# A change to a kernel

A Trainium2 kernel in raw Bass. Each change is traced through the code before it is run; then its result is given, and at the end why.

## The inputs

From the reference program:

~~~python
kernel_name = 'mk_metaformer_d1_conv_nchw128_r2_715e45'
~~~

The reference program's inputs, by name, type and shape:

~~~text
x: float32 [8, 64, 96, 96]
L0_conv_qkv_w: float32 [96, 32]
L0_conv_lepe_w: float32 [32, 1, 3, 3]
L0_conv_bias_table: float32 [49, 8]
L0_ffn_router_w: float32 [64, 8]
L0_ffn_router_b: float32 [8]
L0_ffn_expert_w: float32 [8, 64, 64]
L0_ffn_expert_b: float32 [8, 64]
~~~

## The kernel

This version passes the check below. Parts that the changes do not touch are left out, as marked.

~~~python
from contextlib import ExitStack
import numpy as np
import concourse.bass as bass
from concourse import mybir
FP32 = mybir.dt.float32
BF16 = mybir.dt.bfloat16
ALU = mybir.AluOpType
ACT = mybir.ActivationFunctionType
AX = mybir.AxisListType
B, C, H, W = 8, 64, 96, 96
CH = C // 2
HEADS, HD = 8, 4
SP = 4
TOK = SP * SP
E = 8
ROLL = 2
STRIPS = H // SP
SPX = SP * W
WIN = W // SP
UW = 8
UNITS = WIN // UW
# ... lines 22 to 41 stand in the diff
DEPTH = LAG["tile_out"]
HEAD = -(-DEPTH // PERIOD) * PERIOD
# ... lines 44 to 49 stand in the diff
    def _item(self, lag, span, total):
        at = self.n - LAG[lag]
        if self.turn is None and not 0 <= at // span < total:
            return None
        k = at // span
        return (k if self.turn is None else self.turn * (PERIOD // span) + k), k
    def unit(self, lag):
        return self._item(lag, 1, N_UNIT)
    def strip(self, lag):
        return self._item(lag, UNITS, N_STRIP) if (self.n - LAG[lag]) % UNITS == 0 else None
    def in_strip(self, lag):
        got = self._item(lag, UNITS, N_STRIP)
        return got and (*got, (self.n - LAG[lag]) % UNITS)
    def tile(self, lag):
        return self._item(lag, TSLOT, N_TILE) if (self.n - LAG[lag]) % TSLOT == 0 else None
    def in_tile(self, lag):
        got = self._item(lag, TSLOT, N_TILE)
        return got and (*got, (self.n - LAG[lag]) % TSLOT)
    def image(self, r, per_image):
        return r // per_image if self.turn is None else self.turn + r // per_image
    def later(self, residue, least):
        assert self.turn is None or residue >= least
        return residue >= least
def strips_to(s, count):
    return min(count, N_STRIP) if s.turn is None else count
def tiles_to(s, count):
    return min(count, N_TILE) if s.turn is None else count
# ... lines 77 to 87 left out
def _constants():
# ... lines 89 to 92 left out
    parts = {
# ... lines 94 to 98 left out
        "rank": np.tile(E - np.arange(E), (128, 1)),
# ... lines 100 to 102 left out
    return {name: a.astype(np.float32) for name, a in parts.items()}
def _place(parts):
    at, cols = {}, 0
    for name, a in parts.items():
        at[name] = (cols, a.shape[1])
        cols += a.shape[1]
# ... lines 109 to 117 stand in the diff
    t = np.zeros((128, TABLE_COLS), np.float32)
    def put(name, rows, col, value):
        at, n = TABLE_AT[name]
        t[:, at:at + n][rows, col] = value
    for name, a in CONSTS.items():
        put(name, slice(0, 128), slice(0, a.shape[1]), a)
    for g in range(4):
        roll, half = g // 2, g % 2
        rows = slice(g * CH, (g + 1) * CH)
        for h in range(HD):
            for m in range(HEADS):
                a, b, y = m // 4, m // 2 % 2, m % 2
# ... lines 130 to 140 stand in the diff
                for m in range(4):
                    for j in range(TOK):
# ... lines 143 to 154 stand in the diff
    ctx = ExitStack()
    with ctx:
        def sb(name, shape, dt=FP32):
            return ctx.enter_context(nc.sbuf_tensor(name, shape, dt))
        def sem(name):
            return ctx.enter_context(nc.semaphore(name))
        def sems(name):
            return [sem(name + "0"), sem(name + "1")]
        z = nc.dram_tensor("z", [B, 128, H * W], FP32, kind="Internal").ap()
        xn = nc.dram_tensor("xn", [B, C, H, W], FP32, kind="Internal").ap()
        gate_rows = nc.dram_tensor("gate_rows", [2, GE, SPX], FP32, kind="Internal").ap()
        table = sb("table", [128, TABLE_COLS])
# ... lines 167 to 177 stand in the diff
        v_sb = sb("v_sb", [128, 2, SPX])
        vt = sb("vt", [128, 2, 8, WIN // 2, 4])
        qx = sb("qx", [128, 2, WIN, 2, TOK])
        kx = sb("kx", [128, 2, 4, SPX])
        vx = sb("vx", [128, 2, 32, 2, WIN // 2 * 4])
        prob = sb("prob", [128, 4, UK])
# ... lines 184 to 193 stand in the diff
        z2t = sb("z2t", [128, 2, SPX])
        y = sb("y", [128, 4, SPX])
        yn = sb("yn", [128, 2, SPX])
        ysq = sb("ysq", [128, SPX])
        yrstd = sb("yrstd", [128, SPX])
        logitT = sb("logitT", [GE, SPX])
# ... lines 200 to 226 stand in the diff
        fln_made, frstd_made, yn_made = sem("fln_made"), sem("frstd_made"), sem("yn_made")
        logitT_made, logitT_saved, logit_made = sem("logitT_made"), sem("logitT_saved"), sem("logit_made")
        logit_saved, gap_made, gap_exp, gate_step = (
            sem("logit_saved"), sem("gap_made"), sem("gap_exp"), sem("gate_step"))
        yn_paired = sems("yn_paired")
        gates_made, gateT_made, gateT_saved = sem("gates_made"), sem("gateT_made"), sem("gateT_saved")
        gate_stored, gate_spread = sems("gate_stored"), [sem(f"gate_spread{p}") for p in range(PAIRS)]
        gx_made, expert_made, y_out_made = sem("gx_made"), sem("expert_made"), sem("y_out_made")
        passed = sem("passed")
        def wait_alone(eng, signal, count):
            eng.wait_ge(signal, count)
            eng.sem_inc(passed, 1)
        def windows(rows):
# ... lines 240 to 253 stand in the diff
        block = ctx.enter_context(nc.Block())
        @block.sync
        def _(sp):
            sp.dma_start(table[:, :], tables).then_inc(table_loaded, 16)
            x_flat, xt_flat = x.rearrange("b c r w -> b c (r w)"), x_tile.rearrange("b c r w -> b c (r w)")
            xn_flat = xn.rearrange("b c r w -> b c (r w)")
# ... lines 260 to 267 left out
            def slot(s):
                ahead = s.n + 5
                if ahead % TSLOT == 0 and (s.turn is not None or ahead // TSLOT < N_TILE):
                    r = ahead // TSLOT
                    k = r if s.turn is None else s.turn * IMT + r
                    if r % IMT == 2:
                        wait_alone(sp, xn_stored[r % 2], k // 2 * 32)
                    load_x(r, s.image(r, IMT))
                if ti := s.tile("store_xn"):
                    k, r = ti
                    wait_alone(sp, xn_made, k + 1)
                    im = bass.ds(s.image(r, IMT), 1)
                    for half in range(2):
                        at = (r % IMT * (2 * SP) + half * SP) * W
                        sp.dma_start(xn_flat[im][:, :, at:at + SPX].rearrange("b c n -> c (b n)"),
                                     xa[half * C:(half + 1) * C, r % 2, :]).then_inc(xn_stored[r % 2], 16)
                if ti := s.tile("load_strips"):
                    k, r = ti
                    if r % IMT == 0:
                        wait_alone(sp, xn_stored[r % 2], (k // 2 + 1) * 32)
                    if r % IMT < IMT - 1:
                        wait_alone(sp, xn_stored[(r + 1) % 2], ((k + 1) // 2 + 1) * 32)
                    if s.later(r, 2):
                        wait_alone(sp, k_made, (k - 1) * 2)
                    im, ring, t = bass.ds(s.image(r, IMT), 1), r % 2, r % IMT
                    def put(rows, at, src_c, row, n):
                        sp.dma_start(xs[rows, 2 * ring:2 * ring + 2, :].rearrange("p a n -> p (a n)")[:, at * W:(at + n) * W],
                                     xn_flat[im][:, src_c, row * W:(row + n) * W]
                                     .rearrange("b c n -> c (b n)")).then_inc(xs_loaded[ring], 16)
                    put(slice(0, C), 0, slice(0, C), t * (2 * SP), 2 * SP)
                    for c_to, c_from, nch in ((0, ROLL, C - ROLL), (C - ROLL, 0, ROLL)):
                        rows, src = slice(C + c_to, C + c_to + nch), slice(c_from, c_from + nch)
                        put(rows, 0, src, t * (2 * SP) + ROLL, 2 * SP - ROLL)
                        put(rows, 2 * SP - ROLL, src, (t * (2 * SP) + 2 * SP) % H, ROLL)
                if st := s.strip("store_z"):
                    k, r = st
                    wait_alone(sp, fin_made, k + 1)
# ... lines 305 to 310 stand in the diff
                        last = min(2 * k + 4, N_STRIP)
                        counts = [(last + 1) // 2, last // 2]
                    else:
                        counts = [k + 2, k + 2]
                    for p in range(2):
                        wait_alone(sp, z_stored[p], counts[p] * 16)
                    if s.later(r, 2):
                        wait_alone(sp, y_made, k - 1)
                    t = (r + 1) % IMT
                    im = bass.ds(s.image(r, IMT), 1)
# ... lines 321 to 325 left out
                    def put_z(dst, half, roll, c_to, c_from, n, at, row, rows):
                        part = half * C + c_to * TOK
# ... lines 328 to 336 left out
                    put_rolled(0, 0, (t * (2 * SP) + H - ROLL) % H, ROLL)
                    put_rolled(0, ROLL, t * (2 * SP), SP - ROLL)
                    put_rolled(1, 0, t * (2 * SP) + SP - ROLL, SP)
                if ti := s.tile("store_gates"):
                    k, r = ti
                    wait_alone(sp, gateT_saved, k + 1)
# ... lines 343 to 349 stand in the diff
                        wait_alone(sp, gate_stored[r % 2], (k // 2 + 1) * 16)
                    if s.later(r, 1):
                        wait_alone(sp, gx_made, (k - 1) * PAIRS + p + 1)
                    by_expert = gate_rows[r % 2].rearrange("(f p e) n -> e p f n", f=2, e=2)
                    for odd in range(2):
                        sp.dma_start(gate_wide[odd * C:(odd + 1) * C, p, :, :],
                                     by_expert[odd, p].unsqueeze(0).broadcast_to([C, 2, SPX]))\
                            .then_inc(gate_spread[p], 16)
                if ti := s.tile("tile_out"):
                    k, r = ti
                    wait_alone(sp, y_out_made, k + 1)
                    t = (r + 1) % IMT
                    im = bass.ds(s.image(r, IMT), 1)
# ... lines 363 to 367 left out
            for p in range(2):
                sp.wait_ge(out_stored[p], N_TILE // 2 * 32)
        @block.gpsimd
        def _(pool):
            G = nc.gpsimd
            G.memset(kx[:, :, :, :].rearrange("p a c n -> p (a c n)"), 0.0).then_inc(spread_cleared, 1)
            G.memset(vx[:, :, :, :, :].rearrange("p a c b n -> p (a c b n)"), 0.0).then_inc(spread_cleared, 1)
            pool.wait_ge(spread_cleared, N_SPREAD_CLEARED)
            def slot(s):
# ... lines 377 to 385 left out
                if st := s.strip("spread_v"):
# ... lines 387 to 390 left out
                    for g in range(4):
                        for x in range(2):
                            for odd in range(2):
                                to, at = g * CH + x * TOK, g * CH + odd * TOK
                                col = g // 2 * 16 + g % 2 * 2 + x
# ... lines 396 to 398 left out
                if ti := s.tile("pair_yn"):
                    k, r = ti
                    wait_alone(pool, yn_made, k + 1)
                    if s.later(r, 2):
                        wait_alone(pool, gx_made, (k - 1) * PAIRS)
                    for half in range(2):
# ... lines 405 to 422 stand in the diff
                ex = s.in_tile("experts")
                def expert(place):
                    p = ex and EXPERT_AT.get((ex[2], place))
# ... lines 426 to 429 left out
                    for half in range(2):
                        last = MM(bank_f[half * C:(half + 1) * C, 0:SPX], const("experts")[:, p * C:(p + 1) * C], gx[:, p % 2, half, :],
                                  start=False, stop=(p == PAIRS - 1), skip_group_check=True)
                    last.then_inc(expert_made, 1)
                if u := s.unit("score"):
                    n, r = u
                    k, kr, j = s.in_strip("score")
                    if j == 0:
                        pe.wait_ge(k_spread[kr % 2], (k // 2 + 1) * (K_DMAS * 16))
                        pe.wait_ge(q_saved, (k + 1) * 2)
                    wait_alone(pe, bias_placed, n + 1)
                    for w in range(UW):
                        win = j * UW + w
                        for g in range(4):
                            at = slice(g * CH, g * CH + CH)
                            last = MM(bank_s[r % 2][at, w * KEYS:(w + 1) * KEYS],
                                      qx[at, kr % 2, win, :, :].rearrange("p a i -> p (a i)"),
                                      kx[at, kr % 2, :, win * TOK:(win + 1) * TOK],
                                      start=False, stop=(w == UW - 1), skip_group_check=True)
                    last.then_inc(score_made, 1)
# ... lines 450 to 459 stand in the diff
                    pe.wait_ge(sq_made, k + 1)
                    if s.later(r, 2):
                        pe.wait_ge(k_saved, 2 * k - 3)
                    MM(bank_p[1][:, 0:SPX], const("mean"), sq[:, r % 2, :], start=True, stop=True).then_inc(var_made, 1)
                if st := s.strip("value"):
                    k, r = st
                    pe.wait_ge(xs_loaded[r // 2 % 2], (k // 4 + 1) * (XS_DMAS * 16))
                    if r % 2:
                        pe.wait_ge(sq_made, tiles_to(s, (k - 1) // 2 + 3))
# ... lines 469 to 482 stand in the diff
                        q_last = MM(bank_p[0][at, 0:SPX], wq[at, at], xs[at, r % 4, :], start=True, stop=True)
                        k_last = MM(bank_p[1][to, 0:SPX], wk[at, at], xs[at, r % 4, :], start=True, stop=True)
                    q_last.then_inc(q_made, 1)
                    k_last.then_inc(k_made, 1)
                expert(1)
                if ti := s.tile("logits"):
                    k, r = ti
                    if s.later(r, 1):
# ... lines 491 to 499 stand in the diff
                    pe.wait_ge(probT_made, n + 1)
# ... lines 501 to 507 stand in the diff
                        for c in range(4):
                            ba = c % 2 * 2 + c // 2
                            last = MM(bank_o[32 * c:32 * c + 32, at * TOK:(at + 1) * TOK],
                                      vx[:, kr % 2, :, at % 2, at // 2 * 4 + ba],
                                      probT[:, kr % 2, at, ba * TOK:(ba + 1) * TOK], start=True, stop=True)
                    if j == UNITS - 1:
                        for c in range(4):
                            ba = c % 2 * 2 + c // 2
                            last = MM(bank_d[32 * c:32 * c + 32, 0:SPX], const("ones"),
                                      probT[:, kr % 2, :, ba * TOK:(ba + 1) * TOK], start=True, stop=True)
                    last.then_inc(pv_made, 1)
                if ti := s.tile("centre"):
# ... lines 520 to 523 left out
                    MM(bank_p[0][:, 0:SPX], const("centre"), xa[:, r % 2, :], start=True, stop=True).then_inc(xc_made, 1)
                if ti := s.tile("tile_sum"):
                    k, r = ti
                    pe.wait_ge(y_made, k + 1)
                    pe.wait_ge(k_saved, strips_to(s, 2 * k + 10))
                    MM(bank_p[1][:, 0:SPX], const("centre"), y[:, r % 4, :], start=True, stop=True).then_inc(fc_made, 1)
                if ti := s.tile("tile_variance"):
                    k, r = ti
                    pe.wait_ge(fsq_made, k + 1)
                    pe.wait_ge(q_saved, strips_to(s, 2 * k + 10) * 2)
                    MM(bank_p[0][:, 0:SPX], const("mean"), ysq[:, :], start=True, stop=True).then_inc(fvar_made, 1)
# ... lines 535 to 541 stand in the diff
                    k, r = ti
# ... lines 543 to 549 stand in the diff
            S = nc.scalar
            S.preload_act_table_set("natural_log_exp_and_others")
            act.wait_ge(table_loaded, 16)
            act.wait_ge(banks_written, 2)
# ... lines 554 to 560 stand in the diff
                    S.activation(gate_vec[:, 2, :], gate_vec[:, 2, :], ACT.Exp).then_inc(gap_exp, 1)
                if st := s.strip("divide"):
# ... lines 563 to 569 stand in the diff
                if ti := s.tile("turn_gates"):
                    k, r = ti
# ... lines 572 to 578 stand in the diff
                    S.activation(rstd[:, r % 2, :], bank_p[1][:, 0:SPX], ACT.Ln, bias=const("eps1")).then_inc(ln_made, 1)
                    act.wait_ge(ln_made, k + 1)
                    S.activation(rstd[:, r % 2, :], rstd[:, r % 2, :], ACT.Exp, scale=-0.5).then_inc(rstd_made, 1)
                if st := s.strip("value"):
                    k, r = st
                    act.wait_ge(v_made, k + 1)
# ... lines 585 to 593 stand in the diff
                    S.activation(prob[:, r % 4, :], prob[:, r % 4, :], ACT.Exp).then_inc(exp_made, 1)
                if u := s.unit("place_bias"):
                    n, r = u
                    if s.later(r, 2):
                        act.wait_ge(shifted, n - 1)
                    S.activation(bank_s[r % 2][:, :], bias_tile[:, :, :].rearrange("p n k -> p (n k)"),
                                 ACT.Copy).then_inc(bias_placed, 1)
                if st := s.strip("query_key"):
# ... lines 602 to 605 left out
                    for a in range(2):
                        S.activation(qx[:, r % 2, :, a, :].rearrange("p n (r w) -> p n r w", w=SP),
                                     windows(bank_p[0][:, 0:SPX]), ACT.Copy,
                                     scale=const("mask_q")[:, a:a + 1]).then_inc(q_saved, 1)
                if st := s.strip("query_key"):
# ... lines 611 to 614 left out
                    S.activation(by_window(k_sb[:, r % 2, :]), windows(bank_p[1][:, 0:SPX]),
                                 ACT.Copy).then_inc(k_saved, 1)
                if ti := s.tile("centre"):
                    k, r = ti
# ... lines 619 to 633 stand in the diff
                    if s.later(r, 2):
                        act.wait_ge(yn_paired[r % 2], k // 2 * 64)
                    S.activation(yn[:, r % 2, :], bank_p[1][:, 0:SPX], ACT.Copy).then_inc(fc_saved, 1)
                    S.activation(ysq[:, :], bank_p[1][:, 0:SPX], ACT.Square).then_inc(fsq_made, 1)
                if ti := s.tile("tile_variance"):
                    k, r = ti
                    act.wait_ge(fvar_made, k + 1)
                    S.activation(yrstd[:, :], bank_p[0][:, 0:SPX], ACT.Ln, bias=const("eps2")).then_inc(fln_made, 1)
                    act.wait_ge(fln_made, k + 1)
                    S.activation(yrstd[:, :], yrstd[:, :], ACT.Exp, scale=-0.5).then_inc(frstd_made, 1)
                if ti := s.tile("router"):
                    k, r = ti
                    act.wait_ge(logitT_made, k + 1)
                    S.activation(logitT[:, :], bank_p[1][0:GE, 0:SPX], ACT.Identity,
                                 bias=const("router_bias", GE)).then_inc(logitT_saved, 1)
            pipeline(act, slot)
# ... lines 650 to 657 stand in the diff
            def wide(vec):
                return vec.unsqueeze(2).broadcast_to([128, GT, E])
            rank = const("rank").unsqueeze(1).broadcast_to([128, GT, E])
            one1, one2, tmp, rest2, gates = (gate_tmp[:, k, :] for k in range(5))
            best1, best2, gap, vec, total, inv = (gate_vec[:, k, :] for k in range(6))
            GATE_SPLIT, GATE_STEPS = 12, 17
            def gate_step_of(s, k, r, at):
                if at == 0:
                    dve.wait_ge(logit_saved, k + 1)
                elif at == GATE_SPLIT:
                    dve.wait_ge(gap_exp, k + 1)
                else:
                    dve.wait_ge(gate_step, k * (GATE_STEPS - 2) + (at if at < GATE_SPLIT else at - 1))
                if at == 14 and s.later(r, 1):
                    dve.wait_ge(gateT_made, k)
# ... lines 673 to 698 left out
                done.then_inc(gap_made if at == 11 else gates_made if at == 16 else gate_step, 1)
            def slot(s):
                working = s.in_tile("gates")
# ... lines 702 to 706 left out
                def gate_product(place):
# ... lines 708 to 712 left out
                    if p == 0:
                        dve.wait_ge(yn_paired[r % 2], (k // 2 + 1) * 64)
                    if r * PAIRS + p >= 2:
# ... lines 716 to 732 stand in the diff
                    dve.wait_ge(score_made, n + 1)
                    V.tensor_reduce(row_max[:, r % 2, :], per_row(bank_s[r % 2][:, :]), AX.X, ALU.max).then_inc(max_made, 1)
                gate_work((0, 1), (0, 0))
# ... lines 736 to 742 left out
                if yt := s.tile("tile_out"):
                    k, r = yt
                    dve.wait_ge(expert_made, (k + 1) * PAIRS)
                    if s.later(r, 2):
                        dve.wait_ge(out_stored[r % 2], k // 2 * 32)
                    V.tensor_tensor(y_out[:, r % 2, :], bank_f[:, 0:SPX], y[:, r % 4, :], ALU.add).then_inc(y_out_made, 1)
# ... lines 749 to 755 stand in the diff
                    dve.wait_ge(v_copied, k + 1)
                    if s.later(r, 2):
                        dve.wait_ge(v_spread[r % 2], k // 2 * (V_DMAS * 16))
                    V.transpose(vt[:, r % 2, :, :, :].rearrange("p q n k -> p n q k"), v_sb[:, r % 2, :]).then_inc(vt_made, 1)
                if yt := s.tile("y_first"):
                    k, r = yt
# ... lines 762 to 768 stand in the diff
                    V.tensor_tensor(yn[:, r % 2, :], yn[:, r % 2, :], yrstd[:, :], ALU.mult).then_inc(yn_made, 1)
# ... lines 770 to 794 stand in the diff
                    k, kr, j = s.in_strip("turn_p")
                    dve.wait_ge(exp_made, n + 1)
                    if j == 0 and s.later(kr, 2):
                        dve.wait_ge(pv_made, (k - 1) * UNITS)
# ... lines 799 to 806 stand in the diff
                    V.tensor_tensor(xa[:, r % 2, :], xa[:, r % 2, :], rstd[:, r % 2, :], ALU.mult).then_inc(xn_made, 1)
                gate_work((10, 12), (0, 0))
            pipeline(dve, slot)
def kernel(**inputs):
# ... lines 811 to 815 left out
    order = tile_channels()
# ... lines 817 to 831 left out
~~~

## The check

Each version is built for the chip and then run in the instruction-level simulator with its race detector on. The run must end, and the outputs must be finite and agree with the reference within bounds. A version can fail by a data race, a semaphore race, a deadlock, NaN or inf, wrong values, a read of memory that it has not written, or a refusal by the build. The simulator fills memory that was never written with NaN and refuses most reads of bytes that still belong to an earlier tile.

## Change 1, to the kernel above

~~~diff
--- before.py
+++ after.py
@@ -22,20 +22,17 @@
 UPX = UW * TOK
 KEYS = 4 * TOK
 UK = UW * KEYS
-PADW = W + 2
 TSLOT = 2 * UNITS
 TBLK = SPX // 128
 GE = 2 * E
 N_UNIT, N_STRIP, N_TILE = B * STRIPS * UNITS, B * STRIPS, B * STRIPS // 2
 IMT = STRIPS // 2
 LN1_EPS, LN2_EPS = 1e-6, 1e-5
-POOL_TAPS = 3
 LAG = dict(
     centre=0, variance=1, store_xn=2, load_strips=9, value=11, query_key=12,
     spread_k=13, turn_v=14, place_bias=15, spread_v=17, score=16, shift=17,
     turn_p=19, product=20, divide=23,
-    tap_products=15, pool_taps=16, taps=19, add_taps=24,
-    store_z=24, load_tile=33, y_first=37, y_second=38, tile_sum=39, tile_variance=40, router=41, logits=42,
+    store_z=24, load_halo=29, load_tile=33, conv=34, y_first=37, y_second=38, y_third=38, tile_sum=39, tile_variance=40, router=41, logits=42,
     take_logits=43, gates=45, gap_exp=46, turn_gates=47, pair_yn=47, store_gates=48, spread_gates=49,
     expert_bias=52, products=53, experts=54, tile_out=56)
 PERIOD = STRIPS * UNITS
@@ -44,6 +41,17 @@
 PAIRS = E // 2
 PRODUCT_AT = {(0, 1): 0, (1, 0): 1, (1, 1): 2, (2, 0): 3}
 EXPERT_AT = {(0, 0): 0, (1, 0): 1, (1, 1): 2, (2, 0): 3}
+SIDES = (0, -1, 1)
+HALO = 2 * SP + 2
+BOTH, ROLLED, PLAIN = 0, 1, 2
+def conv_rows(t, half):
+    rows = [[(0, SP, BOTH)], [(0, SP, BOTH)]]
+    if t == 0 and half == 0:
+        rows = [[(0, 1, ROLLED), (1, 2, BOTH), (2, 3, PLAIN), (3, 4, BOTH)],
+                [(0, 1, BOTH), (1, 2, PLAIN), (2, 4, BOTH)]]
+    if t == IMT - 1 and half == 1:
+        rows[1] = [(0, SP - 1, BOTH), (SP - 1, SP, ROLLED)]
+    return rows
 class Slot:
     def __init__(self, number, turn=None):
         self.n, self.turn = number, turn
@@ -109,9 +117,11 @@
     return at, cols
 CONSTS = _constants()
 TABLE_AT, TABLE_COLS = _place({**CONSTS, "wq": CONSTS["ident"], "wk": CONSTS["ident"], "wv": CONSTS["ident"],
-                               "wo": CONSTS["ident"], "taps": np.zeros((128, 9)), "bias": np.zeros((128, KEYS)),
+                               "bias": np.zeros((128, KEYS)),
                                "router": np.zeros((128, GE)), "router_bias": np.zeros((128, 1)),
-                               "experts": np.zeros((128, E // 2 * C)), "expert_bias": np.zeros((128, 128))})
+                               "experts": np.zeros((128, E // 2 * C)), "expert_bias": np.zeros((128, TBLK * 128)),
+                               "v_plain": np.zeros((128, C)), "v_rolled": np.zeros((128, C)),
+                               "taps_plain": np.zeros((128, 6 * C)), "taps_rolled": np.zeros((128, 6 * C))})
 def tile_channels():
     return [half * CH + h * HEADS + c * 2 + y for c in range(4) for h in range(HD) for half in range(2) for y in range(2)]
 def lay_tables(qkv_w, lepe_w, bias_table, router_w, router_b, expert_w, expert_b):
@@ -130,11 +140,7 @@
                 for part, name in ((0, "wq"), (1, "wk")):
                     put(name, rows, g * CH + a * 16 + h * 4 + m % 4, qkv_w[part * CH + h * HEADS + m])
                 here = (h - 1) % HD if roll and a and b else h
-                one = qkv_w[2 * CH + here * HEADS + m]
-                put("wv", rows, g * CH + h * 8 + y * 4 + b * 2 + a, one)
-                at = (a * 2 + b) * CH + roll * 16 + h * 4 + half * 2 + y
-                put("wo", rows, at, one)
-                put("taps", at, slice(0, 9), lepe_w[here * HEADS + m].reshape(9))
+                put("wv", rows, g * CH + h * 8 + y * 4 + b * 2 + a, qkv_w[2 * CH + here * HEADS + m])
     for g in range(4):
         for a in range(2):
             for i in range(TOK):
@@ -143,12 +149,28 @@
                         dr, dw = i // SP - j // SP + SP - 1, i % SP - j % SP + SP - 1
                         put("bias", g * CH + a * TOK + i, m * TOK + j, bias_table[dr * (2 * SP - 1) + dw, a * 4 + m])
     order = tile_channels()
+    for col, channel in enumerate(order):
+        half, o = channel // CH, channel % CH
+        for roll, name in ((0, "plain"), (ROLL, "rolled")):
+            own = (o - roll) % CH
+            for i in range(CH):
+                for copy in range(2):
+                    put("v_" + name, copy * C + (half * CH + i + roll) % C, col, qkv_w[2 * CH + own, i])
+            taps = lepe_w[own].reshape(3, 3)
+            for side in range(3):
+                dw = SIDES[side] + 1
+                put("taps_" + name, slice(0, C), side * C + col, taps[0, dw])
+                put("taps_" + name, slice(C, 128), side * C + col, taps[1, dw])
+                put("taps_" + name, slice(0, C), (3 + side) * C + col, taps[2, dw])
     for half in range(2):
         rows = slice(half * C, (half + 1) * C)
         put("router", rows, slice(half * E, (half + 1) * E), router_w[order])
         for p in range(E // 2):
             put("experts", rows, slice(p * C, (p + 1) * C), expert_w[2 * p + half][np.ix_(order, order)])
-        put("expert_bias", slice(half * E, (half + 1) * E), slice(half * C, (half + 1) * C), expert_b[:, order])
+        for blk in range(TBLK):
+            at = blk * GE + half * E
+            put("expert_bias", slice(at, at + E), slice(blk * 128 + half * C, blk * 128 + (half + 1) * C),
+                expert_b[:, order])
         put("router_bias", slice(half * E, (half + 1) * E), 0, router_b)
     return t
 def metaformer_block(nc, x, x_tile, tables, out):
@@ -167,11 +189,13 @@
         def const(name, rows=128):
             at, n = TABLE_AT[name]
             return table[0:rows, at:at + n]
-        wq, wk, wv, wo, lepe_taps = const("wq"), const("wk"), const("wv"), const("wo"), const("taps")
+        wq, wk, wv = const("wq"), const("wk"), const("wv")
         bias_tile = sb("bias_tile", [128, UW, KEYS])
         xa = sb("xa", [128, 2, SPX])
         xs = sb("xs", [128, 4, SPX])
-        vpad = sb("vpad", [128, (H + 2) * PADW])
+        halo = sb("halo", [128, 2, HALO * W])
+        conv_w = sb("conv_w", [128, 3, 6, C])
+        conv_parts = sb("conv_parts", [128, 2, 6, C])
         sq = sb("sq", [128, 2, SPX])
         rstd = sb("rstd", [128, 2, SPX])
         k_sb = sb("k_sb", [128, 2, SPX])
@@ -184,10 +208,6 @@
         probT = sb("probT", [128, 2, WIN, KEYS])
         row_max = sb("row_max", [128, 2, UW * 4])
         row_inv = sb("row_inv", [128, 2, SPX])
-        att = sb("att", [128, 2, SPX])
-        tap_sb = sb("tap_sb", [128, POOL_TAPS - 1, SPX])
-        lepe_p = sb("lepe_p", [128, 2, SPX])
-        lepe = sb("lepe", [128, 2, SPX])
         fin = sb("fin", [128, 2, SPX])
         xt = sb("xt", [128, 2, SPX])
         z0t = sb("z0t", [128, 2, SPX])
@@ -200,27 +220,26 @@
         logits = sb("logits", [128, TBLK * GE])
         gate_tmp = sb("gate_tmp", [128, 5, TBLK * GE])
         gate_vec = sb("gate_vec", [128, 6, TBLK * 2])
-        gateT = sb("gateT", [GE, 2, SPX])
+        gateT = sb("gateT", [TBLK * GE, 2, 128])
         gate_wide = sb("gate_wide", [128, PAIRS, 2, SPX])
         yn_pair = sb("yn_pair", [128, 2, 2, SPX])
         gx = sb("gx", [128, 2, 2, SPX])
         y_out = sb("y_out", [128, 2, SPX])
         banks = [ctx.enter_context(nc.psum_tensor(f"bank{n}", [128, 512], FP32)) for n in range(8)]
-        bank_s, bank_o, bank_d, bank_p, bank_g, bank_f = banks[0:2], banks[2], banks[3], banks[4:6], banks[6], banks[7]
-        table_loaded, const_made = sem("table_loaded"), sem("const_made")
+        bank_s, bank_o, bank_d, bank_p, bank_c, bank_f = banks[0:2], banks[2], banks[3], banks[4:6], banks[6], banks[7]
+        table_loaded = sem("table_loaded")
         x_loaded, xn_stored, xs_loaded = sems("x_loaded"), sems("xn_stored"), sems("xs_loaded")
         xc_made, xc_saved, sq_made, var_made = sem("xc_made"), sem("xc_saved"), sem("sq_made"), sem("var_made")
         ln_made, rstd_made, xn_made = sem("ln_made"), sem("rstd_made"), sem("xn_made")
-        v_made, v_saved, vo_made = sem("v_made"), sem("v_saved"), sem("vo_made")
+        v_made = sem("v_made")
+        conv_step, conv_w_made, halo_loaded, conv_made = sem("conv_step"), sem("conv_w_made"), sems("halo_loaded"), sem("conv_made")
         q_made, k_made, q_saved, k_saved = sem("q_made"), sem("k_made"), sem("q_saved"), sem("k_saved")
         v_copied, vt_made = sem("v_copied"), sem("vt_made")
         k_spread, v_spread, spread_cleared = sems("k_spread"), sems("v_spread"), sem("spread_cleared")
         banks_written, bias_made, bias_placed = sem("banks_written"), sem("bias_made"), sem("bias_placed")
         score_made, max_made, shifted = sem("score_made"), sem("max_made"), sem("shifted")
         exp_made, probT_made, pv_made = sem("exp_made"), sem("probT_made"), sem("pv_made")
-        log_made, inv_made, picked = sem("log_made"), sem("inv_made"), sem("picked")
-        tap_made, pool_lepe_made, lepe_step, fin_made = (
-            sem("tap_made"), sem("pool_lepe_made"), sem("lepe_step"), sem("fin_made"))
+        log_made, inv_made, fin_made = sem("log_made"), sem("inv_made"), sem("fin_made")
         z_stored, tile_loaded, out_stored = sems("z_stored"), sems("tile_loaded"), sems("out_stored")
         y_step, y_made = sem("y_step"), sem("y_made")
         fc_made, fc_saved, fsq_made, fvar_made = sem("fc_made"), sem("fc_saved"), sem("fsq_made"), sem("fvar_made")
@@ -240,14 +259,16 @@
             return rows.rearrange("p (r n w) -> p n r w", r=SP, w=SP)
         def by_window(flat):
             return flat.rearrange("p (n r w) -> p n r w", r=SP, w=SP)
-        def vrows(r, dr, dw):
-            at = (r % STRIPS) * (SP * PADW) + (dr + 1) * PADW
-            return vpad[:, at:at + SP * PADW].rearrange("p (r w) -> p r w", w=PADW)[:, :, dw + 1:dw + 1 + W]
+        def by_rows(flat):
+            return flat.rearrange("p (r w) -> p r w", w=W)
+        def halos_to(s, r):
+            last = r % IMT
+            return s.image(r, IMT) * 14 + (last // 2 + 1) * 2 + (2 if last >= IMT - 2 else 0)
         def per_row(flat):
             return flat.rearrange("p (r j) -> p r j", j=TOK)
         def over_keys(vec):
             return vec.unsqueeze(2).broadcast_to([128, UW * 4, TOK])
-        LOGITS_AT = SPX
+        SPARE = SPX
         MM = nc.tensor.matmul
         N_SPREAD_CLEARED = 2
         XS_DMAS, TILE_DMAS, K_DMAS, V_DMAS, GATE_DMAS = 5, 10, 8, 16, 2
@@ -305,6 +326,28 @@
                     here = slice(r % STRIPS * SPX, (r % STRIPS + 1) * SPX)
                     sp.dma_start(z[bass.ds(s.image(r, STRIPS), 1)][:, :, here].rearrange("b c n -> c (b n)"),
                                  fin[:, r % 2, :]).then_inc(z_stored[r % 2], 16)
+                if ti := s.tile("load_halo"):
+                    k, r = ti
+                    if s.later(r, 2):
+                        wait_alone(sp, conv_made, k - 1)
+                    t, im = (r + 1) % IMT, bass.ds(s.image(r, IMT), 1)
+                    def put_halo(copy, at, row, n):
+                        sp.dma_start(halo[copy * C:(copy + 1) * C, r % 2, at * W:(at + n) * W],
+                                     xn_flat[im][:, :, row * W:(row + n) * W].rearrange("b c n -> c (b n)"))\
+                            .then_inc(halo_loaded[r % 2], 16)
+                    if t == 0:
+                        put_halo(0, 0, H - 1, 1)
+                        put_halo(0, 1, 0, HALO - 1)
+                        put_halo(1, 0, 0, SP)
+                        put_halo(1, SP, SP, HALO - SP)
+                    elif t == IMT - 1:
+                        put_halo(0, 0, H - HALO + 1, HALO - 1)
+                        put_halo(0, HALO - 1, 0, 1)
+                        put_halo(1, 0, H - 2 * SP, 2 * SP)
+                        put_halo(1, 2 * SP, 0, HALO - 2 * SP)
+                    else:
+                        put_halo(0, 0, t * (2 * SP) - 1, HALO)
+                        put_halo(1, 0, t * (2 * SP), HALO)
                 if ti := s.tile("load_tile"):
                     k, r = ti
                     if s.turn is None:
@@ -343,7 +386,7 @@
                     if s.later(r, 2):
                         for p in range(PAIRS):
                             wait_alone(sp, gate_spread[p], (k - 1) * (GATE_DMAS * 16))
-                    sp.dma_start(gate_rows[r % 2], gateT[:, r % 2, :]).then_inc(gate_stored[r % 2], 16)
+                    sp.dma_start(gate_rows[r % 2].rearrange("g (b n) -> b g n", b=TBLK), gateT[:, r % 2, :]).then_inc(gate_stored[r % 2], 16)
                 if (ti := s.in_tile("spread_gates")) and ti[2] < PAIRS:
                     k, r, p = ti
                     if p == 0:
@@ -405,18 +448,11 @@
                         for to in range(2):
                             pool.dma_start(yn_pair[to * C:(to + 1) * C, r % 2, half, :],
                                            yn[half * C:(half + 1) * C, r % 2, :]).then_inc(yn_paired[r % 2], 16)
-                if st := s.in_strip("pool_taps"):
-                    k, kr, j = st
-                    if j:
-                        pool.wait_ge(tap_made, k * POOL_TAPS + (j + 1))
-                        if j > 1:
-                            pool.wait_ge(pool_lepe_made, k * (POOL_TAPS - 1) + (j - 1))
-                        G.tensor_tensor(lepe_p[:, kr % 2, :], lepe_p[:, kr % 2, :], tap_sb[:, j - 1, :],
-                                        ALU.add).then_inc(pool_lepe_made, 1)
             pipeline(pool, slot)
         @block.tensor
         def _(pe):
             pe.wait_ge(table_loaded, 16)
+            pe.wait_ge(conv_w_made, 1)
             for p in range(2):
                 MM(bank_s[p][:, :], const("ident"), table[:, 0:UK], start=True, stop=True).then_inc(banks_written, 1)
             def slot(s):
@@ -450,10 +486,8 @@
                 if ti := s.tile("turn_gates"):
                     k, r = ti
                     pe.wait_ge(gates_made, k + 1)
-                    for blk in range(TBLK):
-                        last = nc.tensor.transpose(bank_g[0:GE, blk * 128:(blk + 1) * 128],
-                                                   gate_tmp[:, 4, blk * GE:(blk + 1) * GE], const("ident"))
-                    last.then_inc(gateT_made, 1)
+                    nc.tensor.transpose(bank_d[0:TBLK * GE, SPARE:SPARE + 128], gate_tmp[:, 4, :], const("ident"))\
+                        .then_inc(gateT_made, 1)
                 expert(0)
                 if ti := s.tile("variance"):
                     k, r = ti
@@ -469,14 +503,12 @@
                     if ti := s.tile("router"):
                         pe.wait_ge(fln_made, ti[0] + 1)
                     MM(bank_p[0][:, 0:SPX], wv, xs[:, r % 4, :], start=True, stop=True).then_inc(v_made, 1)
+                if st := s.strip("query_key"):
+                    k, r = st
+                    if ti := s.tile("logits"):
+                        pe.wait_ge(logitT_saved, ti[0] + 1)
                     if r % 2:
                         pe.wait_ge(ln_made, tiles_to(s, (k - 1) // 2 + 3))
-                    MM(bank_p[1][:, 0:SPX], wo, xs[:, r % 4, :], start=True, stop=True).then_inc(vo_made, 1)
-                if st := s.strip("query_key"):
-                    k, r = st
-                    if ti := s.tile("logits"):
-                        pe.wait_ge(logitT_saved, ti[0] + 1)
-                    pe.wait_ge(v_saved, k + 1)
                     wait_alone(pe, v_copied, k + 1)
                     for g in range(4):
                         at, to = slice(g * CH, g * CH + CH), slice((g + 2) % 4 * CH, (g + 2) % 4 * CH + CH)
@@ -491,9 +523,29 @@
                         pe.wait_ge(gateT_saved, k)
                     wait_alone(pe, logitT_saved, k + 1)
                     for blk in range(TBLK):
-                        last = nc.tensor.transpose(bank_g[:, LOGITS_AT + blk * GE:LOGITS_AT + (blk + 1) * GE],
+                        last = nc.tensor.transpose(bank_d[:, SPARE + blk * GE:SPARE + (blk + 1) * GE],
                                                    logitT[:, blk * 128:(blk + 1) * 128], const("ident", GE)[:, 0:GE])
                     last.then_inc(logit_made, 1)
+                if (ti := s.in_tile("conv")) and ti[2] < len(SIDES):
+                    k, r, side = ti
+                    t, dw = (r + 1) % IMT, SIDES[side]
+                    if side == 0:
+                        pe.wait_ge(halo_loaded[r % 2], halos_to(s, r) * 16)
+                        if s.later(r, 1):
+                            pe.wait_ge(y_step, k * 2 - 1)
+                    low, high = max(0, -dw), W - max(0, dw)
+                    first = [side == 0, side == 0]
+                    for group, skip in ((0, 0), (1, 2)):
+                        parts = [(half, *rows) for half in range(2) for rows in conv_rows(t, half)[group]]
+                        for half, top, end, which in sorted(parts, key=lambda part: part[1]):
+                            at = half * SP + skip
+                            last = MM(by_rows(bank_c[half * C:(half + 1) * C, 0:SPX])[:, top:end, low:high],
+                                      conv_w[:, which, group * 3 + side, :],
+                                      by_rows(halo[:, r % 2, :])[:, at + top:at + end, low + dw:high + dw],
+                                      start=first[half], stop=(side == 2 and group == 1), skip_group_check=True)
+                            first[half] = False
+                    if side == 2:
+                        last.then_inc(conv_made, 1)
                 if u := s.unit("product"):
                     n, r = u
                     k, kr, j = s.in_strip("product")
@@ -501,7 +553,7 @@
                     if j == 0:
                         pe.wait_ge(v_spread[kr % 2], (k // 2 + 1) * (V_DMAS * 16))
                         if s.later(kr, 1):
-                            pe.wait_ge(picked, k)
+                            pe.wait_ge(fin_made, k)
                             pe.wait_ge(log_made, k)
                     for w in range(UW):
                         at = (j * UW + w)
@@ -535,7 +587,6 @@
                 if ti := s.tile("router"):
                     k, r = ti
                     pe.wait_ge(yn_made, k + 1)
-                    pe.wait_ge(v_saved, strips_to(s, 2 * k + 11))
                     MM(bank_p[1][0:GE, 0:SPX], const("router"), yn[:, r % 2, :], start=True, stop=True)\
                         .then_inc(logitT_made, 1)
                 if ti := s.tile("expert_bias"):
@@ -543,7 +594,9 @@
                     if s.later(r, 1):
                         pe.wait_ge(y_out_made, k)
                     wait_alone(pe, gateT_saved, k + 1)
-                    MM(bank_f[:, 0:SPX], const("expert_bias", GE), gateT[:, r % 2, :], start=True, stop=True)
+                    for blk in range(TBLK):
+                        MM(bank_f[:, blk * 128:(blk + 1) * 128], const("expert_bias", TBLK * GE)[:, blk * 128:(blk + 1) * 128],
+                           gateT[:, r % 2, :], start=(blk == 0), stop=True, skip_group_check=True)
             pipeline(pe, slot)
         @block.scalar
         def _(act):
@@ -554,7 +607,6 @@
             S.activation(bias_tile[:, :, :], const("bias").unsqueeze(1).broadcast_to([128, UW, KEYS]),
                          ACT.Copy).then_inc(bias_made, 1)
             act.wait_ge(bias_made, 1)
-            act.wait_ge(const_made, 1)
             def slot(s):
                 if ti := s.tile("gap_exp"):
                     act.wait_ge(gap_made, ti[0] + 1)
@@ -563,7 +615,7 @@
                     k, r = st
                     act.wait_ge(pv_made, (k + 1) * UNITS)
                     if s.later(r, 2):
-                        act.wait_ge(picked, k - 1)
+                        act.wait_ge(fin_made, k - 1)
                     S.activation(row_inv[:, r % 2, :], bank_d[:, 0:SPX], ACT.Ln).then_inc(log_made, 1)
                     act.wait_ge(log_made, k + 1)
                     S.activation(row_inv[:, r % 2, :], row_inv[:, r % 2, :], ACT.Exp, scale=-1.0).then_inc(inv_made, 1)
@@ -572,7 +624,7 @@
                     act.wait_ge(gateT_made, k + 1)
                     if s.later(r, 2):
                         act.wait_ge(expert_made, (k - 1) * PAIRS)
-                    S.activation(gateT[:, r % 2, :], bank_g[0:GE, 0:SPX], ACT.Copy).then_inc(gateT_saved, 1)
+                    S.activation(gateT[:, r % 2, :], bank_d[0:TBLK * GE, SPARE:SPARE + 128], ACT.Copy).then_inc(gateT_saved, 1)
                 if ti := s.tile("variance"):
                     k, r = ti
                     act.wait_ge(var_made, k + 1)
@@ -585,9 +637,6 @@
                     if s.later(r, 2):
                         act.wait_ge(vt_made, k - 1)
                     S.activation(by_window(v_sb[:, r % 2, :]), windows(bank_p[0][:, 0:SPX]), ACT.Copy).then_inc(v_copied, 1)
-                    act.wait_ge(vo_made, k + 1)
-                    S.activation(vrows(r, 0, 0), bank_p[1][:, 0:SPX].rearrange("p (r w) -> p r w", w=W),
-                                 ACT.Copy).then_inc(v_saved, 1)
                 if u := s.unit("shift"):
                     n, r = u
                     act.wait_ge(shifted, n + 1)
@@ -619,15 +668,6 @@
                     act.wait_ge(xc_made, k + 1)
                     S.activation(xa[:, r % 2, :], bank_p[0][:, 0:SPX], ACT.Copy).then_inc(xc_saved, 1)
                     S.activation(sq[:, r % 2, :], bank_p[0][:, 0:SPX], ACT.Square).then_inc(sq_made, 1)
-                if st := s.in_strip("tap_products"):
-                    k, r, j = st
-                    if j == 0 and s.later(r, 2):
-                        act.wait_ge(lepe_step, (k - 2) * (9 - POOL_TAPS) + 1)
-                    elif j and r:
-                        act.wait_ge(pool_lepe_made, (k - 1) * (POOL_TAPS - 1) + j)
-                    product = tap_sb[:, j - 1, :] if j else lepe_p[:, r % 2, :]
-                    S.activation(product.rearrange("p (r w) -> p r w", w=W), vrows(r, -1, j - 1), ACT.Copy,
-                                 scale=lepe_taps[:, j:j + 1]).then_inc(tap_made, 1)
                 if ti := s.tile("tile_sum"):
                     k, r = ti
                     act.wait_ge(fc_made, k + 1)
@@ -650,8 +690,19 @@
         @block.vector
         def _(dve):
             V = nc.vector
-            V.memset(vpad[:, :], 0.0).then_inc(const_made, 1)
             dve.wait_ge(table_loaded, 16)
+            for which, name in ((0, "plain"), (1, "rolled")):
+                V.tensor_tensor(conv_parts[:, which, :, :], const("taps_" + name).rearrange("p (t c) -> p t c", c=C),
+                                const("v_" + name).unsqueeze(1).broadcast_to([128, 6, C]), ALU.mult)\
+                    .then_inc(conv_step, 1)
+            dve.wait_ge(conv_step, 2)
+            for which in (BOTH, ROLLED, PLAIN):
+                V.tensor_tensor(conv_w[:, which, :, :], conv_parts[:, 0, :, :], conv_parts[:, 1, :, :],
+                                ALU.add).then_inc(conv_step, 1)
+            dve.wait_ge(conv_step, 5)
+            V.tensor_copy(conv_w[0:C, ROLLED, :, :], conv_parts[0:C, 1, :, :]).then_inc(conv_step, 1)
+            dve.wait_ge(conv_step, 6)
+            V.tensor_copy(conv_w[0:C, PLAIN, :, :], conv_parts[0:C, 0, :, :]).then_inc(conv_w_made, 1)
             GT = TBLK * 2
             def per_e(v):
                 return v.rearrange("p (t e) -> p t e", e=E)
@@ -716,17 +767,6 @@
                         dve.wait_ge(expert_made, k * PAIRS + p - 1)
                     V.tensor_tensor(gx[:, p % 2, :, :], gate_wide[:, p, :, :], yn_pair[:, r % 2, :, :], ALU.mult)\
                         .then_inc(gx_made, 1)
-                def tap(k, r, j):
-                    acc = lepe[:, r % 2, :].rearrange("p (r w) -> p r w", w=W)
-                    first = lepe_p[:, r % 2, :].rearrange("p (r w) -> p r w", w=W)
-                    if j == 0:
-                        dve.wait_ge(v_saved, strips_to(s, k + 2))
-                        dve.wait_ge(pool_lepe_made, (k + 1) * (POOL_TAPS - 1))
-                    else:
-                        dve.wait_ge(lepe_step, k * (9 - POOL_TAPS) + j)
-                    t = POOL_TAPS + j
-                    V.scalar_tensor_tensor(acc, vrows(r, t // 3 - 1, t % 3 - 1), lepe_taps[:, t:t + 1],
-                                           first if j == 0 else acc, ALU.mult, ALU.add).then_inc(lepe_step, 1)
                 shift = s.unit("shift")
                 if shift:
                     n, r = shift
@@ -749,7 +789,10 @@
                 if st := s.strip("divide"):
                     k, r = st
                     dve.wait_ge(inv_made, k + 1)
-                    V.tensor_tensor(att[:, r % 2, :], bank_o[:, 0:SPX], row_inv[:, r % 2, :], ALU.mult).then_inc(picked, 1)
+                    if s.later(r, 2):
+                        dve.wait_ge(z_stored[r % 2], k // 2 * 16)
+                    V.tensor_tensor(windows(fin[:, r % 2, :]), by_window(bank_o[:, 0:SPX]),
+                                    by_window(row_inv[:, r % 2, :]), ALU.mult).then_inc(fin_made, 1)
                 gate_work((2, 3), (13, 14))
                 if st := s.strip("turn_v"):
                     k, r = st
@@ -762,7 +805,8 @@
                     dve.wait_ge(tile_loaded[r % 2], (k // 2 + 1) * (TILE_DMAS * 16))
                     if s.later(r, 4):
                         dve.wait_ge(y_out_made, k - 3)
-                    V.tensor_tensor(y[:, r % 4, :], xt[:, r % 2, :], z0t[:, r % 2, :], ALU.add).then_inc(y_step, 1)
+                    dve.wait_ge(conv_made, k + 1)
+                    V.tensor_tensor(y[:, r % 4, :], bank_c[:, 0:SPX], xt[:, r % 2, :], ALU.add).then_inc(y_step, 1)
                 if yt := s.tile("router"):
                     k, r = yt
                     dve.wait_ge(frstd_made, k + 1)
@@ -770,25 +814,18 @@
                 if ti := s.tile("take_logits"):
                     k, r = ti
                     dve.wait_ge(logit_made, k + 1)
-                    V.tensor_copy(logits[:, :], bank_g[:, LOGITS_AT:LOGITS_AT + TBLK * GE]).then_inc(logit_saved, 1)
+                    V.tensor_copy(logits[:, :], bank_d[:, SPARE:SPARE + TBLK * GE]).then_inc(logit_saved, 1)
                 gate_work((3, 4), (14, 15))
                 if yt := s.tile("y_second"):
                     k, r = yt
-                    dve.wait_ge(y_step, k + 1)
-                    V.tensor_tensor(y[:, r % 4, :], y[:, r % 4, :], z2t[:, r % 2, :], ALU.add).then_inc(y_made, 1)
-                if st := s.strip("add_taps"):
-                    k, r = st
-                    if s.later(r, 2):
-                        dve.wait_ge(z_stored[r % 2], k // 2 * 16)
-                    dve.wait_ge(lepe_step, (k + 1) * (9 - POOL_TAPS))
-                    dve.wait_ge(picked, k + 1)
-                    V.tensor_tensor(windows(fin[:, r % 2, :]), by_window(att[:, r % 2, :]),
-                                    windows(lepe[:, r % 2, :]), ALU.add).then_inc(fin_made, 1)
+                    dve.wait_ge(y_step, k * 2 + 1)
+                    V.tensor_tensor(y[:, r % 4, :], y[:, r % 4, :], z0t[:, r % 2, :], ALU.add).then_inc(y_step, 1)
                 gate_work((4, 6), (15, 16))
                 gate_product(1)
-                taps = s.in_strip("taps")
-                if taps:
-                    tap(taps[0], taps[1], 2 * taps[2])
+                if yt := s.tile("y_third"):
+                    k, r = yt
+                    dve.wait_ge(y_step, k * 2 + 2)
+                    V.tensor_tensor(y[:, r % 4, :], y[:, r % 4, :], z2t[:, r % 2, :], ALU.add).then_inc(y_made, 1)
                 gate_work((6, 8), (16, 17))
                 if u := s.unit("turn_p"):
                     n, r = u
@@ -799,8 +836,6 @@
                     V.transpose(probT[:, kr % 2, j * UW:(j + 1) * UW, :].rearrange("p n k -> p (n k)"),
                                 prob[:, r % 4, :]).then_inc(probT_made, 1)
                 gate_work((8, 10), (0, 0))
-                if taps:
-                    tap(taps[0], taps[1], 2 * taps[2] + 1)
                 if ti := s.tile("variance"):
                     k, r = ti
                     dve.wait_ge(rstd_made, k + 1)
~~~

### Trace

1. Hunks in order.
- LAG drops the tap stages and adds load_halo=29, conv=34, y_third=38; `conv_rows` is new.
- The table gains v_plain/v_rolled, taps_plain/taps_rolled and a 48-row expert_bias.
- `halo`, `conv_w`, `conv_parts` replace vpad, att, tap_sb, lepe_p, lepe. gateT becomes [48, 2, 128].
- bank_g becomes bank_c (conv). Its old logits and gate transposes move to bank_d columns 384..511 (SPARE).
- SP: load_halo and the gate_rows store. Pool: taps removed.
- PE: turn_gates, value, query_key, logits, conv, product, router, expert_bias. ACT: picked becomes fin_made, taps removed. DVE: conv weights, direct fin, three y steps.

2. Constants. UNITS = 24/8 = 3, TSLOT = 6, IMT = 12, SPX = 384, TBLK = 3, GE = 16. SPARE + 128 = 512 and SPARE + 48 = 432, so both fit in one 2 KiB bank. vpad alone was 98·98·4 = 38,416 bytes per partition. The additions are halo 7,680, conv_w 4,608, conv_parts 3,072 and about 5 KiB of table, so space shrinks.

3. Conv weights. DVE makes two products (conv_step 2), three sums (5), one half copy (6) and the last copy (conv_w_made 1), each after a wait on the previous group. PE waits `conv_w_made, 1`. The lower rows of ROLLED and PLAIN keep the sum and the upper rows are replaced. Every byte is written first; closed.

4. Halo. Is xn stored before it is read? For r=0, t=1 at slot 29, row 16 is needed (tile 2). load_strips r=3 at slot 27 already waited for tiles up to 4 on SP. For r=10, t=11 at slot 89, load_strips r=10 at slot 69 waited for tile 11. Counts per image: ring 0 has five loads of 2 and one of 4, which is 14; ring 1 is the same. halos_to gives (10//2+1)*2+2 = 14 at r=10. Reuse waits `conv_made, k-1`, which covers tile k-2. Closed.

5. Conv values. Copy 0 starts one row above copy 1. Group 0 at index i supplies taps 0 and 1; group 1 with skip 2 supplies tap 2 from copy 0, with zeros in copy 1. At t=0 row 0 the upper row is H-1, ROLLED; row 2's upper neighbour is PLAIN; row 1's lower neighbour is PLAIN. The last row of t=11 takes row 0, ROLLED. These match a two-row roll with zero padding. The weights keep the half as the old table did, with own = (o-2) mod 32. Per half, only the first matmul has start=True, clearing the bank in its two quadrants (the Trainium skill, PSUM page); later rows find clear bits and overwrite, then accumulate. Closed.

6. bank_c reuse. y_step rises twice per tile: y_first of tile k-1 is increment 2k-1. PE waits `y_step, k * 2 - 1`, and y_first waits conv_made k+1. Ordered.

7. bank_p[1]. Without v_saved, does query_key k overwrite a bank still being read? v_copied k+1 comes from ACT slot 3k+11, after the k_saved activation of slot 3k+9 in a FIFO queue. ln_made is still awaited for odd strips: at k=2m+1, count m+3 covers the variance of slot 6m+13. router at 6k+41 follows tile_sum's `k_saved, 2k+10` wait, and value no longer writes this bank. Closed.

8. gateT, fin. The transpose of [128,48] gives [48,128]; ACT saves 48 rows; expert_bias uses 48 contraction rows with start only on block 0, whose clear lets blocks 1 and 2 overwrite. The store reorders (b g) n to g, b, n. fin waits on z_stored, and bank_o and row_inv reuse wait on fin_made. Closed.

9. bank_d now has three engines on it. Slots mod 6: the ones matmuls run at product j=2, n ≡ 22 mod 3, so slots 1 and 4; ACT's divide Ln at 2 and 5; logits at 0; take_logits (DVE read) at 1; turn_gates (PE write, ACT read) at 5.

10. Logits write against the Ln of slot 5. PE waits logitT_saved k+1, and ACT's router of slot 5 follows the divide in its FIFO queue. It also waits gateT_saved k, which covers ACT's read of the earlier gate transpose. Closed.

11. Does the slot 1 ones matmul wait for take_logits? PE in slot 1 waits on bias_placed (ACT slot 0), sq_made, and `probT_made, n + 1` (DVE turn_p of slot 0). The product waits on fin_made and log_made apply only at j==0, slots 2 and 5. Only take_logits raises logit_saved, and no printed PE line waits on it. Experts p=1,2 at slot 1 need gx of slots 0 and 1 at most; the p=2 product of DVE slot 1 comes at place 1, after take_logits in the DVE queue. Its expert is EXPERT_AT (1,1), that is `expert(1)`, which stands before product in the PE slot.

12. That partly corrects step 11. Expert p=2 at slot 54+1 needs gx p=2 from slot 53+2 = 55, the same slot. If expert waits gx_made (that line is left out), product follows DVE's place-1 gx, hence take_logits, once experts run. For the first tiles, though, logits begin at slot 42 and take_logits at slot 43, while experts start at 54. At slots 43 and 49 no expert exists, so the ones matmul of strip 7 at slot 43 is unordered against `V.tensor_copy(logits[:, :], bank_d[...])`.

13. turn_gates at slot 47. The PE transpose waits only `gates_made, k + 1`, whose last step DVE runs in slot 46. ACT's `S.activation(row_inv..., bank_d[:, 0:SPX], ACT.Ln)` is in slot 47 and needs pv_made from PE slot 46. PE's score in slot 47 needs bias_placed from ACT slot 46 only. So the transpose writes bank_d partitions 0..47 while Ln may read the same quadrants. The columns differ, yet the Trainium skill's PSUM page says disjoint columns of one bank × quadrant still collide between TensorE and a reader.

14. Forecast. The arithmetic, halo counts and other banks hold. Two bank_d pairs have no ordering wait: the ones matmul against take_logits, and the gate transpose against Ln. Their bytes are disjoint, so failure rests on bank-level conflict, which the check names. A PSUM bank race at slot 43 or 47 is expected first. Were it to pass, the riskiest new access would be the take_logits read.

Verdict before the run: it fails with a data race (chance of passing: 35 in 100).

### Result

The version failed with a data race.

~~~text
PsumBankConflict: PSUM bank conflict (core 0): PE WRITE(bank3) and the earlier DVE READ(bank3) both use PSUM bank 3, partitions 0-31, and nothing orders them: the earlier instruction is DVE instruction #115 and engine PE is only synchronized with DVE instructions through #111.
Prior Instruction I-29267 : DVE TensorCopy wait:S[logit_made]>=1 out=[dt.float32@logits_set:[[48, 128], [1, 48]]] in=[dt.float32@bank3_set+384:[[512, 128], [1, 48]]]  update:S[logit_saved]++1
Current Instruction I-8690 :  PE Matmult out=[dt.float32@bank3_set:[[512, 32], [1, 384]]] in=[dt.float32@probT_set+1536:[[3072, 128], [64, 24], [1, 16]], dt.float32@table_set+386:[[2429, 128], [1, 32]]] start_tensor_calc=True stop_tensor_calc=True tile_size=(128, 32) tile_position=(0, 0) 
~~~

## Trying a fix

Step 12 found it: PE's ones `Matmult` writes `bank3` (`bank_d`) with no wait covering DVE #115, the `logits` copy; PE knows DVE through #111. A repair can make it await `logit_saved`. Step 13's transpose against `Ln` can be ordered by `log_made` likewise.

~~~diff
--- before.py
+++ after.py
@@ -487,4 +487,5 @@
                     k, r = ti
                     pe.wait_ge(gates_made, k + 1)
+                    pe.wait_ge(log_made, strips_to(s, 2 * k + 9))
                     nc.tensor.transpose(bank_d[0:TBLK * GE, SPARE:SPARE + 128], gate_tmp[:, 4, :], const("ident"))\
                         .then_inc(gateT_made, 1)
@@ -564,4 +565,6 @@
                                       probT[:, kr % 2, at, ba * TOK:(ba + 1) * TOK], start=True, stop=True)
                     if j == UNITS - 1:
+                        if ti := s.tile("take_logits"):
+                            pe.wait_ge(logit_saved, ti[0] + 1)
                         for c in range(4):
                             ba = c % 2 * 2 + c // 2
~~~

The ones matmul follows the copy of its slot, and the `Ln` of the next slot follows through `pv_made`. At slot 6k+47 the `Ln` belongs to strip 2k+8, so count 2k+9 orders the transpose, clamped at the tail. Both counts come from work needing only earlier slots, or PE work standing ahead of the wait, so no cycle appears. The remaining risk is a fault in the convolution or a wait in left-out lines that this race hid. Chance of passing: 80 in 100.

The patched version passed the check.

The run confirms both waits free of deadlock; no chip ran the patched version. The patch cures the slot 43 fault. The `log_made` wait had no run alone. The forecast's "no cycle appears" rests partly on left-out lines, such as `gate_product`. Given up are the overlap of the ones matmul with the logit copy and of the gate transpose with `Ln`. By the printed slots the `logit_saved` wait could also stand beside `probT_made`; that was not run.

## Why change 1 failed

The deciding rule is the one the skill's PSUM page states and the check applied: accesses of two engines must be ordered by bank and quadrant, and disjoint columns do not help. In the kernel before, the logit and gate transposes had their own `bank_g`, and that protected them. A chip would be harmed where the accesses overlap: the PSUM page gives `PSUM_COLLISION` and wrong read data.

The trace in hindsight. Steps 11 and 12 decided it: slot 43, strip 7, no PE wait on `logit_saved`.

False: step 11, "the p=2 product of DVE slot 1", and step 12, "from slot 53+2 = 55, the same slot": `PRODUCT_AT` has (1, 1): 2, so that product runs in slot 54, before slot 55's `take_logits`. Later tiles therefore gain no order from it; the expert wait is a left-out line. Step 2's "about 5 KiB of table" is loose: 1,152 columns, 4,608 bytes, are added, or 1,015 columns, 4,060 bytes, net of the removed `wo` and `taps`. Step 14, "which the check names": the check lists a data race and names no bank conflict; the message shows that one is caught all the same.

Step 14, "Two bank_d pairs", is one short by the printed waits. In the failing version the `Ln` of slot 44 waits on `pv_made` from PE slot 43 and on nothing that follows `take_logits`, so that ACT read and the DVE read of slot 43 are unordered on one bank too, and two engines' reads of one bank and quadrant also collide on a chip. The patched version closes this pair as well: `pv_made` now comes after the wait on `logit_saved`.

Step 13's second pair, gate transpose against `Ln`, follows from the printed waits, but no run showed it. The patched version orders it by `log_made`. The failing run settles the slot 43 pair only, and the passing run does not show that the `log_made` wait was needed.

To carry over. When a change puts a second use into the spare columns of a PSUM bank, check that each engine's access to that whole bank and quadrant is ordered by a wait against every other engine's, even where the columns are disjoint.
